# A change to a kernel

A Trainium2 kernel in Tile for eight cores. Each change is traced through the code before it is run; then its result is given, and at the end why.

## The inputs

From the reference program:

~~~python
kernel_name = 'mk_hybrid_d1_jaxref_r4_96247f'
~~~

The reference program's inputs, by name, type and shape, before any split over the cores:

~~~text
L0_attn_a_x: bfloat16 [16, 512, 256]
L0_attn_a_ln_gamma: bfloat16 [256]
L0_attn_a_ln_beta: bfloat16 [256]
L0_attn_a_Wq: bfloat16 [256, 256]
L0_attn_a_bq: bfloat16 [256]
L0_attn_a_Wk: bfloat16 [256, 256]
L0_attn_a_bk: bfloat16 [256]
L0_attn_a_Wv: bfloat16 [256, 256]
L0_attn_a_bv: bfloat16 [256]
L0_attn_a_Wo: bfloat16 [256, 256]
L0_attn_a_bo: bfloat16 [256]
L0_attn_b_Wq: bfloat16 [256, 256]
L0_attn_b_bq: bfloat16 [256]
L0_attn_b_Wk: bfloat16 [256, 256]
L0_attn_b_bk: bfloat16 [256]
L0_attn_b_Wv: bfloat16 [256, 256]
L0_attn_b_bv: bfloat16 [256]
L0_attn_b_Wo: bfloat16 [256, 256]
L0_attn_b_bo: bfloat16 [256]
L0_attn_b_pos_bias: bfloat16 [16, 1023]
L0_ffn_w_gate: bfloat16 [704, 256]
L0_ffn_w_up: bfloat16 [704, 256]
L0_ffn_w_down: bfloat16 [256, 704]
~~~

## The kernel

This version passes the check below. Parts that the changes do not touch are left out, as marked.

~~~python
import numpy as np
import ml_dtypes
import concourse.bass as bass
import concourse.tile as tile
from concourse import mybir
F32 = mybir.dt.float32
BF = mybir.dt.bfloat16
FP16 = mybir.dt.float16
U16 = mybir.dt.uint16
AF = mybir.ActivationFunctionType
ALU = mybir.AluOpType
AX = mybir.AxisListType
PSUM = bass.MemoryType.PSUM
D = 256
L = 512
# ... lines 16 to 18 left out
EPS = 1e-5
NEG = -1.0e9
PFX_A = "L0_attn_a_"
PFX_B = "L0_attn_b_"
# ... lines 23 to 26 left out
def _bf(a):
    return np.asarray(a, np.float32).astype(ml_dtypes.bfloat16)
def _consts():
    c = {}
    c["ident"] = _bf(np.eye(128))
    j64 = np.zeros((128, 64))
    for p in range(128):
        j64[p, 63 - p % 64] = 1.0
    c["j64"] = _bf(j64)
    neg = np.zeros((128, 2, 128))
    i64 = np.zeros((128, 64))
    for p in range(128):
        i64[p, p % 64] = 1.0
        for cc in range(2):
            neg[p, cc, : 64 * cc + p % 64] = NEG
    c["negm"] = _bf(neg.reshape(128, 256))
    c["i64"] = _bf(i64)
    dsel = np.zeros((128, 2, 4, 32))
    sel = np.zeros((128, 4, 2, 128))
    for q in range(4):
        for r in range(4):
            for cc in range(2):
                dsel[32 * r + 16, cc, q, cc * 16 + 4 * q + r] = 1.0
                sel[cc * 16 + 4 * q + r, q, cc, 32 * r : 32 * r + 16] = 1.0
    c["dsel"] = _bf(dsel.reshape(128, 256))
    c["sel"] = _bf(sel.reshape(128, 8 * 128))
    blk = np.zeros((128, 128))
    for p in range(128):
# ... lines 55 to 61 stand in the diff
    rope = np.concatenate([np.cos(fr).T[m], np.sin(fr).T[m]], axis=1).astype(np.float32)
# ... lines 63 to 87 stand in the diff
    nc = k.nc
# ... lines 89 to 159 stand in the diff
    return out
def prep_b(k, ins):
    nc, cp, sp = k.nc, k.const, k.prep
    k.wB = {}
    for n in ("Wq", "Wk", "Wv", "Wo"):
        t = sp.tile([128, 2, D], BF, name="rawB_" + n, tag="raw", bufs=4)
        src = ins[PFX_B + n]
        if n == "Wo":
            for kk in range(2):
                nc.sync.dma_start(
                    out=t[:, kk, :],
                    in_=src[:, :].rearrange("(b t) f -> t b f", t=16)[8 * kk : 8 * kk + 8],
                )
            tp = sp.tile([128, 2, 512], BF, name="padB_" + n, tag="wopad")
            nc.gpsimd.memset(tp[:], 0.0)
            for o in range(2):
                nc.gpsimd.tensor_copy(
                    tp[:, o, :].rearrange("p (h e) -> p h e", e=32)[:, :, 0:16], t[:, o, :].rearrange("p (h e) -> p h e", e=16)
                )
            nk = 4
        else:
            nc.sync.dma_start(out=t[:], in_=src[:, :].rearrange("(k p) f -> p k f", p=128))
            tp = sp.tile([128, 2, D], BF, name="permB_" + n, tag="perm")
            for o in range(2):
                nc.gpsimd.tensor_copy(tp[:, o, :].rearrange("p (t b) -> p t b", t=16), t[:, o, :].rearrange("p (b t) -> p t b", t=16))
            nk = 2
        pad = n in ("Wq", "Wk")
        wt = cp.tile([128, nk, 512 if pad else D], BF, name="wB_" + n)
        if pad:
            nc.gpsimd.memset(wt[:], 0.0)
# ... lines 190 to 196 stand in the diff
                    wt[:, kk, :].rearrange("p (h e) -> p h e", e=32)[:, :, 0:16], ps[:, kk, :].rearrange("p (h e) -> p h e", e=16)
                )
# ... lines 199 to 207 stand in the diff
    for i, n in enumerate(("bq", "bk")):
        pv = prow[:, i * 512 : (i + 1) * 512].rearrange("a (h e) -> a h e", e=32)
        nc.vector.tensor_copy(pv[:, :, 0:16], rows[:, i * D : (i + 1) * D].rearrange("a (h e) -> a h e", e=16))
        if n == "bk":
            nc.vector.memset(pv[:, :, 16:17], 1.0)
    k.bvB = cp.tile([1, D], BF, name="bvB")
    nc.sync.dma_start(out=k.bvB[:], in_=ins[PFX_B + "bv"][:].rearrange("(a f) -> a f", a=1))
# ... lines 215 to 221 stand in the diff
        t = cp.tile([128, 960], BF, name=f"T{c}")
        for g in range(2):
            src = bass.AP(base.tensor, base.offset + (4 * (c // 2) + c % 2 + 2 * g) * 1023, [[1, 64], [1, 960]])
            nc.sync.dma_start(out=t[64 * g : 64 * g + 64, :], in_=src)
        k.T.append(t)
def quant_w(k, src, P, C, N, nm):
    nc, sp = k.nc, k.prep
    nb = N // 16
    v = nc.vector
    ab = sp.tile([P, C, N], BF, name="qab" + nm)
    v.tensor_scalar(ab[:].bitcast(U16), src[:].bitcast(U16), 0x7FFF, None, ALU.bitwise_and)
    sc = sp.tile([P, C, nb], F32, name="qsc" + nm)
    v.tensor_reduce(sc[:], ab[:].rearrange("p c (b t) -> p c b t", t=16), AX.X, ALU.max)
    v.tensor_scalar(sc[:], sc[:], 1.0 / 6.0, 1e-12, ALU.mult, ALU.max)
    rs = sp.tile([P, C, nb], F32, name="qrs" + nm)
    v.reciprocal(rs[:], sc[:])
    v.tensor_scalar(rs[:], rs[:], 2.0**-14, None, ALU.mult)
    v.tensor_scalar(sc[:], sc[:], 2.0**14, None, ALU.mult)
    xs = sp.tile([P, C, N], FP16, name="qxs" + nm)
    out = sp.tile([P, C, N], BF, name="qout" + nm)
    for c in range(C):
        v.tensor_tensor(
            xs[:, c, :].rearrange("p (b t) -> p b t", t=16),
            src[:, c, :].rearrange("p (b t) -> p b t", t=16),
            rs[:, c, :].unsqueeze(2).to_broadcast([P, nb, 16]),
            ALU.mult,
        )
    q = ab[:].bitcast(U16)
    v.tensor_scalar(q, xs[:].bitcast(U16), -0.25, 1.0 / 512.0, ALU.add, ALU.mult)
    v.tensor_scalar(xs[:].bitcast(U16), q, 512.0, None, ALU.mult)
    for c in range(C):
        v.tensor_tensor(
            out[:, c, :].rearrange("p (t b) -> p b t", t=16),
            xs[:, c, :].rearrange("p (b t) -> p b t", t=16),
            sc[:, c, :].unsqueeze(2).to_broadcast([P, nb, 16]),
            ALU.mult,
        )
    return out
def load_ffn(k, ins):
    nc, sp = k.nc, k.prep
    pid = nc.sync.partition_id()
    k.rawgu = sp.tile([88, 2, D], BF, name="raw_gu")
    for w, n in enumerate(("gate", "up")):
        src = ins["L0_ffn_w_" + n][:, :].rearrange("(b c tt) f -> c tt b f", c=8, tt=2)
        for tt in range(2):
            nc.sync.dma_start(out=k.rawgu[tt * 44 : (tt + 1) * 44, w, :], in_=src[bass.ds(pid, 1), tt])
    k.rawd = sp.tile([32, 1, FF], BF, name="raw_d")
    src = ins["L0_ffn_w_down"][:, :].rearrange("(b c tt) f -> c tt b f", c=8, tt=2)
    for tt in range(2):
        nc.sync.dma_start(out=k.rawd[tt * 16 : (tt + 1) * 16, 0, :], in_=src[bass.ds(pid, 1), tt])
def prep_ffn(k):
    nc, cp, sp = k.nc, k.const, k.prep
# ... lines 274 to 282 stand in the diff
            o = w * 176 + kk * 88
            nc.tensor.transpose(ps[:, o : o + 88], qgu[:, w, kk * 128 : (kk + 1) * 128], k.ident[0:88, 0:88])
    for c in range(6):
        n = 128 if c < 5 else 64
# ... lines 287 to 296 stand in the diff
        inc = cc.remote_dma_broadcast_einops(k.wall[:], mine[:], remote_sem=recv, repeat="R p f -> S p R f")
        cc.wait_inc(recv, inc, acquire=[k.wall[:]])
def w_gu(k, w, kk, n0):
    o = w * 176 + kk * 88
    return k.wall[:, n0 // 88 : n0 // 88 + 4, o : o + 88]
def w_down(k, c, n):
    return k.wall[0:n, :, 352 + 32 * c : 384 + 32 * c]
# ... lines 304 to 316 stand in the diff
def transpose_in(k, src, xt, n0, eng):
    nc = k.nc
    n = src.shape[1]
# ... lines 320 to 326 stand in the diff
    else:
        nc.vector.tensor_copy(dst, ps[:])
def proj(k, xt, w, ch, name):
    nc = k.nc
    ps = mm_tile(k, [128, L], F32, name)
    for kk in range(2):
        nc.tensor.matmul(ps[:], lhsT=w[:, kk, ch * 128 : (ch + 1) * 128], rhs=xt[:, kk, :], start=kk == 0, stop=kk == 1)
    return ps
def proj_v(k, xt, wv, bv, vp):
    nc = k.nc
    for j in range(0, 4, 2):
        ps = mm_tile(k, [128, 2, D], F32, "pv")
        for jj in range(2):
            for kk in range(2):
                nc.tensor.matmul(
                    ps[:, jj, :],
                    lhsT=xt[:, kk, (j + jj) * 128 : (j + jj + 1) * 128],
                    rhs=wv[:, kk, :],
                    start=kk == 0,
                    stop=False,
                )
            nc.tensor.matmul(ps[:, jj, :], lhsT=k.ones[0:1, 0:128], rhs=bv[:], start=False, stop=True)
        nc.vector.tensor_copy(
            vp[:, j : j + 2, :].rearrange("p j (h e) -> p j h e", e=32)[:, :, :, 0:16],
            ps[:].rearrange("p j (h e) -> p j h e", e=16),
        )
def qk_a(k, st):
    nc = k.nc
    xt = st.xt
    q = k.work.tile([128, 2, L], BF, name="qA", tag="q")
    kt = k.work.tile([128, 4, 2, L], BF, name="kA", tag="k")
    kv = [kt[:, p] for p in range(4)]
    for ch in range(2):
        for i, n in enumerate(("Wq", "Wk")):
            p0 = proj(k, xt, k.wA[n], ch, "p0")
            t1 = k.work.tile([128, L], F32, name="rt1", tag="rt1")
            nc.vector.scalar_tensor_tensor(t1[:], p0[:], k.bA[:, 4 * i + ch : 4 * i + ch + 1], k.cosT, ALU.add, ALU.mult)
            p1 = proj(k, xt, k.wA[n + "r"], ch, "p1")
            t2 = k.work.tile([128, L], F32, name="rt2", tag="rt2")
            nc.vector.scalar_tensor_tensor(t2[:], p1[:], k.bA[:, 4 * i + 2 + ch : 4 * i + 3 + ch], k.sinT, ALU.add, ALU.mult)
            if n == "Wq":
                nc.gpsimd.tensor_tensor(q[:, ch, :], t1[:], t2[:], ALU.add)
            else:
                kr = k.work.tile([128, L], BF, name="kr", tag="kr")
# ... lines 371 to 377 stand in the diff
    xt = st.xt
    q = k.work.tile([128, 4, L], BF, name="qB", tag="q")
    kt = k.work.tile([128, 2, 4, L], BF, name="kB", tag="k")
    for c in range(4):
        p0 = mm_tile(k, [128, L], F32, "p0")
        for kk in range(2):
            nc.tensor.matmul(
                p0[:], lhsT=k.wB["Wq"][:, kk, c * 128 : (c + 1) * 128], rhs=xt[:, kk, :], start=kk == 0, stop=False, skip_group_check=True
# ... lines 386 to 399 stand in the diff
    nc = k.nc
    q0 = ih * HL
    if kind == "A":
        kc, qc = st.kv[2 * quad + p][:, ch], st.q[:, ch]
    else:
        kc, qc = st.kv[p][:, 2 * ch + quad], st.q[:, 2 * ch + quad]
    for c in range(2):
        for x in range(2):
            rows = slice(64 * x, 64 * x + 64)
            nc.tensor.matmul(
                s[64 * c : 64 * c + 64, x, i0:HL],
                lhsT=kc[rows, jb * 128 + 64 * c : jb * 128 + 64 * c + 64],
                rhs=qc[rows, q0 + i0 : q0 + HL],
                start=True,
                stop=kind == "A" and jb // 2 != ih,
                tile_position=(64 * x, 64 * c),
            )
    if kind == "A" and jb // 2 != ih:
        return
    for c in range(2):
        for x in range(2):
            rows = slice(64 * x, 64 * x + 64)
            if kind == "A":
                lhsT, rhs, w = k.i64[rows, :], k.negm[rows, 128 * c : 128 * c + 128], 128
            else:
                x0 = 448 - 128 * jb - 64 * c + q0
                lhsT, rhs, w = k.j64[rows, :], k.T[2 * (2 * ch + quad) + p][rows, x0 : x0 + HL], HL
            nc.tensor.matmul(
                s[64 * c : 64 * c + 64, x, i0 : i0 + w], lhsT=lhsT, rhs=rhs, start=False, stop=True, tile_position=(64 * x, 64 * c)
            )
def attention(k, kind, st, vp, ih):
    nc = k.nc
    nj = 2 * ih + 2 if kind == "A" else 4
    ob = k.work.tile([128, 4, HL], BF, name="ob", tag="ob")
    def pv(o, pt, ch, jb, i0):
        for quad in range(2):
            for r in range(4):
                h = ch * 8 + (4 * (r // 2) + 2 * quad + r % 2 if kind == "A" else 4 * quad + r)
                nc.tensor.matmul(
                    o[32 * r : 32 * r + 32, quad, i0:HL],
                    lhsT=vp[:, jb, 32 * h : 32 * h + 32],
                    rhs=pt[:, 4 * quad + r, i0:HL],
# ... lines 442 to 444 left out
                    skip_group_check=True,
                )
        if jb == nj - 1:
            nc.scalar.copy(ob[:, 2 * ch : 2 * ch + 2, :], o[:])
            if ch == 1:
                st.done[ih] = ob
    for ch in range(2):
        o = k.po.tile([128, 2, HL], F32, name="o")
        for jb in range(nj):
            i0 = max(0, jb * 128 - ih * HL) if kind == "A" else 0
            pt = k.ppool.tile([128, 8, HL], BF, name="pt")
            for quad in range(2):
                for p in range(2):
# ... lines 458 to 464 stand in the diff
                    k.pvq.append(lambda o=o, pt=pt, c=ch, j=jb, z=i0: pv(o, pt, c, j, z))
                yield
# ... lines 467 to 474 stand in the diff
    for c in range(2):
        for q in range(4):
            nc.tensor.matmul(den[:], lhsT=k.dsel[:, c, q, :], rhs=ob[:, q, c * 128 : (c + 1) * 128], start=n == 0, stop=n == 7)
            n += 1
# ... lines 479 to 484 stand in the diff
        for q in range(2):
            for c in range(2):
                nc.tensor.matmul(
# ... lines 488 to 500 stand in the diff
            nc.tensor.matmul(ps[:, i, :], lhsT=on[:, q, i * 128 : (i + 1) * 128], rhs=wo[:, q, :], start=q == 0, stop=False)
        nc.tensor.matmul(ps[:, i, :], lhsT=k.ones[0:1, 0:128], rhs=bo[:], start=False, stop=True)
# ... lines 503 to 533 stand in the diff
    st.res = k.resid.tile([128, 4, D], F32, name="resA", tag="r")
    for i in range(4):
        g.tensor_scalar(
            st.res[:, i, :].rearrange("p (t b) -> p t b", t=16),
            xin[:, i, :].rearrange("p (b t) -> p t b", t=16),
            r1[:, i : i + 1],
            nm[:, i : i + 1],
            ALU.mult,
            ALU.add,
        )
# ... lines 544 to 563 stand in the diff
    qp = k.qpool
    ab = qp.tile([128, n, width], BF, name="ab" + nm)
    nc.vector.tensor_scalar(ab[:].bitcast(U16), src[:].bitcast(U16), 0x7FFF, None, ALU.bitwise_and)
    wdt = width
    while wdt > nb:
        hf = wdt // 2
        nc.vector.tensor_tensor(ab[:, :, 0:hf], ab[:, :, 0:hf], ab[:, :, hf:wdt], ALU.max)
        wdt = hf
    sc = qp.tile([128, n, nb], F32, name="sc" + nm)
    nc.vector.tensor_scalar(sc[:], ab[:, :, 0:nb], post / 6.0, 1e-12, ALU.mult, ALU.max)
    rs = qp.tile([128, n, nb], F32, name="rs" + nm)
    nc.vector.reciprocal(rs[:], sc[:])
    rsb = qp.tile([128, n, nb], BF, name="rsb" + nm)
    nc.vector.tensor_scalar(rsb[:], rs[:], post * 2.0**-14, None, ALU.mult)
    scb = qp.tile([128, n, nb], BF, name="scb" + nm)
    nc.vector.tensor_scalar(scb[:], sc[:], 2.0**14, None, ALU.mult)
    xs = src[:].bitcast(FP16)
    def v4(t):
        return t.rearrange("p n (t b) -> p n t b", t=16)
    def bc(t):
        return t[:].unsqueeze(2).to_broadcast([128, n, 16, nb])
# ... lines 585 to 607 stand in the diff
            if tail:
                g = k.ps.tile([128, 2, L], F32, name="s")[:, 0, 0:352]
            else:
                g = mm_tile(k, [128, 352], F32, "g")[:, :]
            u = mm_tile(k, [128, 352], F32, "u")[:, :]
            for w, ps in ((0, g), (1, u)):
                for kk in range(2):
                    nc.tensor.matmul(
                        ps, lhsT=xt[:, kk, ii * 128 : (ii + 1) * 128], rhs=w_gu(k, w, kk, n0), start=kk == 0, stop=kk == 1
                    )
            if tail:
                sg = k.work.tile([128, 352], BF, name="sgt", tag="sg")
                nc.scalar.activation(sg[:], g, AF.Silu)
            else:
                th = k.work.tile([128, 352], F32, name="th", tag="th")
                nc.scalar.activation(th[:], g, AF.Tanh, scale=0.5)
# ... lines 624 to 669 stand in the diff
    k.tc, k.nc = tc, nc
    x = ins["L0_attn_a_x"]
# ... lines 672 to 678 stand in the diff
        tc.tile_pool(name="qpool", bufs=2) as k.qpool,
        tc.tile_pool(name="ps", bufs=2, space=PSUM) as k.ps,
        tc.tile_pool(name="po", bufs=1, space=PSUM) as k.po,
# ... lines 682 to 704 stand in the diff
            return t
        def epi_a(b, ih):
            if ih == 0:
                stage(b, "x1")
            yield from epilogue(k, st[b], ih, k.woA, k.boA, st[b].res, st[b].x1)
        def epi_b(b, ih):
            if ih == 0:
                stage(b, "x3")
            yield from epilogue(k, st[b], ih, k.wB["Wo"], k.boB, st[b].x2, st[b].x3)
        def ffn1(b, ih):
            if ih == 0:
                stage(b, "x2")
# ... lines 717 to 723 stand in the diff
                    d[:].rearrange("p (t b) -> p t b", t=16),
# ... lines 725 to 745 stand in the diff
    spans = ((0, 6), (6, 8))
    every = [nc.dram_tensor(f"every{n}", [128, 8, (b - a) * D], BF) for n, (a, b) in enumerate(spans)]
    def send(cc, n, sem):
        a, b = spans[n]
        mine = obf[:, a:b, :].rearrange("p i f -> p (i f)")
        return cc.remote_dma_broadcast_einops(every[n][:, :, :], mine, remote_sem=sem, repeat="R p f -> S p R f")
    def store(n):
        a, b = spans[n]
        for r in range(8):
            eng = nc.sync if r % 2 == 0 else nc.scalar
            eng.dma_start(out=o[r, :, a:b, :], in_=every[n][:, r, :].rearrange("p (i f) -> p i f", f=D))
    with tc.collective(replica_groups=[list(range(8))], shared_outs=[e[:, :, :] for e in every], sems=2) as cc:
        s0, s1 = cc.sems
        inc0 = send(cc, 0, s0)
        last()
        cc.wait_inc(s0, inc0, acquire=[every[0][:, :, :]])
        store(0)
        inc1 = send(cc, 1, s1)
        cc.wait_inc(s1, inc1, acquire=[every[1][:, :, :]])
        store(1)
~~~

## The check

Each version is built for the chip and then run in the instruction-level simulator with its race detector on. The run must end, and the outputs must be finite and agree with the reference within bounds. A version can fail by a data race, a semaphore race, a deadlock, NaN or inf, wrong values, a read of memory that it has not written, or a refusal by the build. The simulator fills memory that was never written with NaN and refuses most reads of bytes that still belong to an earlier tile. Tile gives a tile its slot at its first write; tiles of one tag take their slots in the order in which the code first writes them, while other ready work may be reordered; a deadlock over slots is found when the kernel is built.

## Change 1, to the kernel above

~~~diff
--- before.py
+++ after.py
@@ -55,7 +55,7 @@
         if p % 32 < 16:
             blk[p, p // 32 * 32 + 16] = -STAND_BETA * 4.0
     c["blk"] = _bf(blk)
-    c["ones"] = _bf(np.ones((128, L)))
+    c["ones"] = _bf(np.ones((128, 128)))
     inv = 1.0 / 10000.0 ** (np.arange(0, 16, 2, dtype=np.float32) / 16)
     fr = np.arange(L, dtype=np.float32)[:, None] * inv[None, :].astype(np.float32)
     m = (np.arange(128) % 16) // 2
@@ -63,25 +63,38 @@
     p = np.arange(128)
     masks = [(p // 16) % 4 == e for e in range(4)] + [(p // 32) % 2 == e for e in range(2)]
     masks = np.stack(masks, axis=1).astype(np.float32)
-    c["f32c"] = np.concatenate([rope, masks, -0.5 * np.ones((128, 4), np.float32)], axis=1)
+    c["rope"] = rope
+    c["small"] = np.concatenate([masks, -0.5 * np.ones((128, 4), np.float32)], axis=1)
     return c
 class Ctx:
     pass
 def load_consts(k):
     nc, cp = k.nc, k.const
     cs = _consts()
-    for name, arr in cs.items():
-        d = nc.inline_tensor(arr, name="cst_" + name)
-        t = cp.tile(list(arr.shape), F32 if arr.dtype == np.float32 else BF, name="c_" + name)
-        nc.scalar.dma_start(out=t[:], in_=d[:, :])
-        setattr(k, name, t)
-    k.dsel = k.dsel[:].rearrange("p (c q m) -> p c q m", c=2, q=4)
-    k.sel = k.sel[:].rearrange("p (q c m) -> p q c m", q=4, c=2)
-    k.cosT = k.f32c[:, 0:L]
-    k.sinT = k.f32c[:, L : 2 * L]
-    k.mA = [k.f32c[:, 2 * L + e : 2 * L + e + 1] for e in range(4)]
-    k.mB = [k.f32c[:, 2 * L + 4 + e : 2 * L + 5 + e] for e in range(2)]
-    k.mhalf = k.f32c[:, 2 * L + 6 : 2 * L + 10]
+    first = ("ident", "ones")
+    later = ("i64", "negm", "j64", "dsel", "sel", "blk")
+    for group, names in (("c0", first), ("c1", later)):
+        arr = np.concatenate([cs[n] for n in names], axis=1)
+        d = nc.inline_tensor(arr, name="cst_" + group)
+        t = cp.tile(list(arr.shape), BF, name=group)
+        k.loads[group] = lambda t=t, d=d: nc.scalar.dma_start(out=t[:], in_=d[:, :])
+        o = 0
+        for n in names:
+            w = cs[n].shape[1]
+            setattr(k, n, t[:, o : o + w])
+            o += w
+    for n in ("rope", "small"):
+        d = nc.inline_tensor(cs[n], name="cst_" + n)
+        t = cp.tile(list(cs[n].shape), F32, name=n)
+        k.loads[n] = lambda t=t, d=d: nc.scalar.dma_start(out=t[:], in_=d[:, :])
+        setattr(k, n, t)
+    k.dsel = k.dsel.rearrange("p (c q m) -> p c q m", c=2, q=4)
+    k.sel = k.sel.rearrange("p (q c m) -> p q c m", q=4, c=2)
+    k.cosT = k.rope[:, 0:L]
+    k.sinT = k.rope[:, L : 2 * L]
+    k.mA = [k.small[:, e : e + 1] for e in range(4)]
+    k.mB = [k.small[:, 4 + e : 5 + e] for e in range(2)]
+    k.mhalf = k.small[:, 6:10]
 def mm_tile(k, shape, dt, name):
     return k.pmm.tile(shape, dt, name=name, tag="mm")
 def row_to_col(k, dst_ap, row_ap):
@@ -89,71 +102,66 @@
     n = row_ap.shape[1] // 128
     ps = mm_tile(k, [128, n], F32, "r2c")
     for i in range(n):
-        nc.tensor.matmul(ps[:, i : i + 1], lhsT=row_ap[:, i * 128 : (i + 1) * 128], rhs=k.one32[:], start=True, stop=True)
+        nc.tensor.matmul(
+            ps[:, i : i + 1], lhsT=row_ap[:, i * 128 : (i + 1) * 128], rhs=k.ones[0:1, 0:1], start=True, stop=True
+        )
     nc.vector.tensor_copy(dst_ap, ps[:, :])
 def prep_a(k, ins):
     nc, cp, sp = k.nc, k.const, k.prep
-    w = {}
-    for n in ("Wq", "Wk", "Wv"):
-        t = sp.tile([128, 2, D], BF, name="raw_" + n, tag="raw", bufs=4)
-        nc.sync.dma_start(out=t[:], in_=ins[PFX_A + n][:, :].rearrange("(k p) o -> p k o", p=128))
-        w[n] = t
-    gam = sp.tile([128, 2], BF, name="gam")
-    bet = sp.tile([128, 2], BF, name="bet")
-    rows = sp.tile([1, 4 * D], BF, name="rowsA", tag="rows")
-    nc.scalar.dma_start(out=gam[:], in_=ins[PFX_A + "ln_gamma"][:].rearrange("(k p) -> p k", p=128))
-    nc.scalar.dma_start(out=bet[:], in_=ins[PFX_A + "ln_beta"][:].rearrange("(k p) -> p k", p=128))
-    for i, n in enumerate(("bq", "bk", "bv", "bo")):
-        nc.scalar.dma_start(out=rows[:, i * D : (i + 1) * D], in_=ins[PFX_A + n][:].rearrange("(a f) -> a f", a=1))
-    gam32 = sp.tile([128, 2], F32, name="gam32")
-    nc.vector.tensor_copy(gam32[:], gam[:])
-    k.one32 = cp.tile([1, 1], F32, name="one32")
-    nc.vector.memset(k.one32[:], 1.0)
     k.wA = {}
     for n in ("Wq", "Wk", "Wv"):
-        t = cp.tile([128, 2, D], BF, name="wA_" + n)
-        for kk in range(2):
-            if n == "Wq":
-                nc.vector.tensor_scalar(t[:, kk, :], w[n][:, kk, :], gam32[:, kk : kk + 1], 0.25, ALU.mult, ALU.mult)
-            else:
-                nc.vector.tensor_scalar(t[:, kk, :], w[n][:, kk, :], gam32[:, kk : kk + 1], None, ALU.mult)
-        k.wA[n] = t
-        if n != "Wv":
-            r = cp.tile([128, 2, D], BF, name="wAr_" + n)
-            tv = t[:].rearrange("p k (m two) -> p k m two", two=2)
-            rv = r[:].rearrange("p k (m two) -> p k m two", two=2)
-            nc.scalar.mul(rv[:, :, :, 0], tv[:, :, :, 1], -1.0)
-            nc.scalar.copy(rv[:, :, :, 1], tv[:, :, :, 0])
-            k.wA[n + "r"] = r
-    brow = sp.tile([1, 4 * D], F32, name="browA", tag="brow")
+        k.wA[n] = cp.tile([128, 2, D], BF, name="wA_" + n)
+    k.brow = sp.tile([1, 8, 128], BF, name="browA", tag="browA")
     k.bvA = cp.tile([1, D], BF, name="bvA")
-    for i, n in enumerate(("Wq", "Wk", "Wv")):
-        ps = mm_tile(k, [1, D], F32, "brow")
-        for kk in range(2):
-            nc.tensor.matmul(ps[:], lhsT=bet[:, kk : kk + 1], rhs=w[n][:, kk, :], start=kk == 0, stop=kk == 1)
-        if n == "Wv":
-            nc.vector.tensor_tensor(k.bvA[:], ps[:], rows[:, 2 * D : 3 * D], ALU.add)
-        else:
-            dst = brow[:, 2 * i * D : (2 * i + 1) * D]
-            rot = brow[:, (2 * i + 1) * D : (2 * i + 2) * D].rearrange("a (m two) -> a m two", two=2)
-            nc.vector.tensor_tensor(dst, ps[:], rows[:, i * D : (i + 1) * D], ALU.add)
-            if n == "Wq":
-                nc.vector.tensor_scalar(dst, dst, 0.25, None, ALU.mult)
-            dv = dst.rearrange("a (m two) -> a m two", two=2)
-            nc.vector.tensor_scalar(rot[:, :, 0], dv[:, :, 1], -1.0, None, ALU.mult)
-            nc.vector.tensor_copy(rot[:, :, 1], dv[:, :, 0])
-    k.bA = cp.tile([128, 8], F32, name="bA")
-    row_to_col(k, k.bA[:], brow[:, :])
+    k.gam = cp.tile([128, D], BF, name="gam")
+    k.bet = cp.tile([128, D], BF, name="bet")
+    def ld_w(n):
+        nc.sync.dma_start(out=k.wA[n][:], in_=ins[PFX_A + n][:, :].rearrange("(k p) o -> p k o", p=128))
+    def ld_row(dst, n):
+        nc.sync.dma_start(out=dst, in_=ins[PFX_A + n][:].rearrange("(a f) -> a f", a=1))
+    def ld_bcast(dst, n):
+        src = ins[PFX_A + n][:]
+        nc.scalar.dma_start(out=dst[:], in_=bass.AP(src.tensor, src.offset, [[0, 128], [1, D]]))
+    k.loads["small"]()
+    ld_bcast(k.gam, "ln_gamma")
+    ld_bcast(k.bet, "ln_beta")
+    k.loads["c0"]()
+    k.loads["rope"]()
+    for i, n in enumerate(("q", "k")):
+        ld_w("W" + n)
+        ld_row(k.brow[:, 4 * i : 4 * i + 2, :].rearrange("a c f -> a (c f)"), "b" + n)
+    ld_w("Wv")
+    ld_row(k.bvA[:], "bv")
+    k.loads["c1"]()
+def bias_a(k):
+    nc = k.nc
+    for n in ("Wq", "Wk"):
+        t = k.wA[n]
+        r = k.const.tile([128, 2, D], BF, name="wAr_" + n)
+        tv = t[:].rearrange("p k (m two) -> p k m two", two=2)
+        rv = r[:].rearrange("p k (m two) -> p k m two", two=2)
+        nc.scalar.mul(rv[:, :, :, 0], tv[:, :, :, 1], -1.0)
+        nc.gpsimd.tensor_copy(rv[:, :, :, 1], tv[:, :, :, 0])
+        k.wA[n + "r"] = r
+    v = k.brow[:].rearrange("a (i j c) (m two) -> a i j (c m) two", i=2, j=2, two=2)
+    nc.vector.tensor_scalar(v[:, :, 1, :, 0], v[:, :, 0, :, 1], -1.0, None, ALU.mult)
+    nc.vector.tensor_copy(v[:, :, 1, :, 1], v[:, :, 0, :, 0])
+    k.bA = k.const.tile([128, 8], F32, name="bA")
+    row_to_col(k, k.bA[:], k.brow[:].rearrange("a c f -> a (c f)"))
+def prep_wo(k, ins):
+    nc, cp, sp = k.nc, k.const, k.prep
     wo = sp.tile([128, 4, D], BF, name="raw_Wo", tag="wopad")
     nc.gpsimd.memset(wo[:], 0.0)
     src = ins[PFX_A + "Wo"][:, :].rearrange("(c x u p d) o -> x p d c u o", c=2, x=2, u=2, p=2)
     for r in range(4):
         for c in range(2):
             nc.sync.dma_start(out=wo[32 * r : 32 * r + 16, 2 * c : 2 * c + 2, :], in_=src[r // 2, r % 2][:, c])
+    bo = sp.tile([1, D], BF, name="rowboA")
+    nc.sync.dma_start(out=bo[:], in_=ins[PFX_A + "bo"][:].rearrange("(a f) -> a f", a=1))
     k.woA = cp.tile([128, 4, D], BF, name="woA")
     for q in range(4):
-        nc.scalar.copy(k.woA[:, q, :].rearrange("p (t b) -> p t b", t=16), wo[:, q, :].rearrange("p (b t) -> p t b", t=16))
-    k.boA = perm_row(k, "A", rows[:, 3 * D : 4 * D])
+        nc.gpsimd.tensor_copy(k.woA[:, q, :].rearrange("p (t b) -> p t b", t=16), wo[:, q, :].rearrange("p (b t) -> p t b", t=16))
+    k.boA = perm_row(k, "A", bo[:])
 def perm_row(k, tagn, row):
     out = k.const.tile([1, D], BF, name="bo" + tagn)
     k.nc.vector.tensor_copy(out[:].rearrange("a (t b) -> a t b", t=16), row.rearrange("a (b t) -> a t b", t=16))
@@ -190,7 +198,7 @@
         ps = mm_tile(k, [128, nk, D], BF, "wBt")
         for kk in range(nk):
             for o in range(2):
-                nc.tensor.transpose(ps[:, kk, o * 128 : (o + 1) * 128], tp[:, o, kk * 128 : (kk + 1) * 128], k.ident[:])
+                nc.tensor.transpose(ps[:, kk, o * 128 : (o + 1) * 128], tp[:, o, kk * 128 : (kk + 1) * 128], k.ident)
         if pad:
             for kk in range(2):
                 nc.vector.tensor_copy(
@@ -199,9 +207,9 @@
         else:
             nc.vector.tensor_copy(wt[:], ps[:])
         k.wB[n] = wt
-        yield
+        yield 0.4, 0.4, 1.0
     rows = sp.tile([1, 3 * D], BF, name="rowsB", tag="rowsB")
-    prow = sp.tile([1, 4 * D], F32, name="prowB", tag="brow")
+    prow = sp.tile([1, 4 * D], BF, name="prowB", tag="browB")
     nc.vector.memset(prow[:], 0.0)
     for i, n in enumerate(("bq", "bk", "bo")):
         nc.sync.dma_start(out=rows[:, i * D : (i + 1) * D], in_=ins[PFX_B + n][:].rearrange("(a f) -> a f", a=1))
@@ -215,7 +223,7 @@
     k.bB = cp.tile([128, 8], F32, name="bB")
     row_to_col(k, k.bB[:], prow[:, :])
     k.boB = perm_row(k, "B", rows[:, 2 * D : 3 * D])
-    yield
+    yield 0.4, 0.4, 1.0
     base = ins[PFX_B + "pos_bias"][:, :]
     k.T = []
     for c in range(8):
@@ -274,9 +282,9 @@
     mine = sp.tile([128, 544], BF, name="wmine")
     nc.gpsimd.memset(mine[:, 512:544], 0.0)
     qgu = quant_w(k, k.rawgu, 88, 2, D, "gu")
-    yield
+    yield 0.4, 0.4, 1.0
     qd = quant_w(k, k.rawd, 32, 1, FF, "d")
-    yield
+    yield 0.4, 0.4, 1.0
     ps = mm_tile(k, [128, 544], BF, "wt")
     for w in range(2):
         for kk in range(2):
@@ -287,10 +295,10 @@
         nc.tensor.transpose(ps[0:n, 352 + 32 * c : 384 + 32 * c], qd[:, 0, c * 128 : c * 128 + n], k.ident[0:32, 0:32])
     nc.scalar.copy(mine[:, 0:512], ps[:, 0:512])
     nc.scalar.copy(mine[0:64, 512:544], ps[0:64, 512:544])
-    yield
+    yield 0.4, 0.4, 1.0
     k.wall = cp.tile([128, 8, 544], BF, name="wall")
     share_weights(k, mine)
-    yield
+    yield 0.4, 0.4, 1.0
 def share_weights(k, mine):
     with k.tc.collective(replica_groups=[list(range(8))], shared_outs=[k.wall[:]], sems=1) as cc:
         (recv,) = cc.sems
@@ -304,13 +312,13 @@
 def ln_stats(k, tiles):
     nc = k.nc
     n = len(tiles)
-    st = k.small.tile([128, n, 6], F32, name="bnst")
-    mv = k.small.tile([128, n, 2], F32, name="bnmv")
+    st = k.sm.tile([128, n, 6], F32, name="bnst")
+    mv = k.sm.tile([128, n, 2], F32, name="bnmv")
     for i in range(n):
         nc.vector.bn_stats(st[:, i, :], tiles[i])
         nc.vector.bn_aggr(mv[:, i, :], st[:, i, :])
-    ve = k.small.tile([128, n], F32, name="bnve")
-    rstd = k.small.tile([128, n], F32, name="bnrs")
+    ve = k.sm.tile([128, n], F32, name="bnve")
+    rstd = k.sm.tile([128, n], F32, name="bnrs")
     nc.gpsimd.tensor_scalar(ve[:], mv[:, :, 1], EPS, None, ALU.add)
     nc.gpsimd.tensor_tensor(rstd[:], ve[:], k.mhalf[:, 0:n], ALU.pow)
     return mv, rstd
@@ -320,7 +328,7 @@
     ps = mm_tile(k, [128, 2, n * 128], BF, "tin")
     for i in range(n):
         for kk in range(2):
-            nc.tensor.transpose(ps[:, kk, i * 128 : (i + 1) * 128], src[:, i, kk * 128 : (kk + 1) * 128], k.ident[:])
+            nc.tensor.transpose(ps[:, kk, i * 128 : (i + 1) * 128], src[:, i, kk * 128 : (kk + 1) * 128], k.ident)
     dst = xt[:, :, n0 * 128 : (n0 + n) * 128]
     if eng == "act":
         nc.scalar.copy(dst, ps[:])
@@ -371,7 +379,7 @@
                 nc.gpsimd.tensor_tensor(kr[:], t1[:], t2[:], ALU.add)
                 for p in range(4):
                     nc.vector.tensor_scalar(kv[p][:, ch, :], kr[:], k.mA[p], None, ALU.mult)
-            yield
+            yield 0.9, 1.4, 0.0
     st.q, st.kv = q, kv
 def qk_b(k, st):
     nc = k.nc
@@ -386,14 +394,15 @@
             )
         sq = k.work.tile([128, L], BF, name="sq", tag="sq")
         nc.scalar.activation(sq[:], p0[:], AF.Square, bias=k.bB[:, c : c + 1])
-        nc.tensor.matmul(p0[:], lhsT=k.blk[:], rhs=sq[:], start=False, stop=True, skip_group_check=True)
-        nc.vector.tensor_scalar(q[:, c, :], p0[:], k.bB[:, c : c + 1], 0.25, ALU.add, ALU.mult)
         p1 = proj(k, xt, k.wB["Wk"], c, "p1")
         kr = k.work.tile([128, L], BF, name="kr", tag="kr")
         nc.scalar.activation(kr[:], p1[:], AF.Identity, bias=k.bB[:, 4 + c : 5 + c])
         for p in range(2):
             nc.vector.tensor_scalar(kt[:, p, c, :], kr[:], k.mB[p], None, ALU.mult)
-        yield
+        yield 0.9, 0.0, 0.6
+        nc.tensor.matmul(p0[:], lhsT=k.blk, rhs=sq[:], start=False, stop=True, skip_group_check=True)
+        nc.vector.tensor_scalar(q[:, c, :], p0[:], k.bB[:, c : c + 1], 0.25, ALU.add, ALU.mult)
+        yield 0.3, 0.4, 0.0
     st.q, st.kv = q, [kt[:, p] for p in range(2)]
 HL = L // 2
 def scores(k, kind, st, s, ch, jb, ih, i0, quad, p):
@@ -458,7 +467,7 @@
                     s = k.ps.tile([128, 2, L], F32, name="s")
                     scores(k, kind, st, s, ch, jb, ih, i0, quad, p)
                     b = 4 * quad + p
-                    nc.scalar.activation(pt[:, b : b + 3 : 2, i0:HL], s[:, :, i0:HL], AF.Exp)
+                    nc.scalar.activation(pt[:, b : b + 3 : 2, i0:HL], s[:, :, i0:HL], AF.Exp, scale=0.25 if kind == "A" else 1.0)
                 if quad == 0 and k.pvq:
                     k.pvq.pop(0)()
                 if quad == 1:
@@ -467,8 +476,10 @@
 def flush(k):
     while k.pvq:
         k.pvq.pop(0)()
-def normalise(k, st, ih):
-    nc = k.nc
+def epilogue(k, st, ih, wo, bo, res, dst):
+    nc = k.nc
+    while st.done[ih] is None:
+        yield None
     ob = st.done[ih]
     den = mm_tile(k, [32, 128], F32, "den")
     n = 0
@@ -479,6 +490,7 @@
     rdb = k.work.tile([32, 128], BF, name="rdb", tag="rdb")
     with nc.allow_low_precision("bf16 softmax normaliser"):
         nc.vector.reciprocal(rdb[:], den[:])
+    yield 0.5, 0.9, 0.4
     on = k.work.tile([128, 4, HL], BF, name="on", tag="on")
     for ch in range(2):
         rb = mm_tile(k, [128, 2, HL], F32, "rb")
@@ -488,13 +500,7 @@
                     rb[:, q, c * 128 : (c + 1) * 128], lhsT=k.sel[0:32, 2 * ch + q, c, :], rhs=rdb[:], start=True, stop=True
                 )
         nc.vector.tensor_tensor(on[:, 2 * ch : 2 * ch + 2, :], ob[:, 2 * ch : 2 * ch + 2, :], rb[:], ALU.mult)
-    return on
-def epilogue(k, st, ih, wo, bo, res, dst):
-    nc = k.nc
-    while st.done[ih] is None:
-        yield
-    on = normalise(k, st, ih)
-    yield
+    yield 0.5, 1.2, 0.3
     ps = mm_tile(k, [128, 2, D], F32, "op")
     for i in range(2):
         for q in range(4):
@@ -503,31 +509,40 @@
     sl = slice(2 * ih, 2 * ih + 2)
     nc.vector.tensor_tensor(dst[:, sl, :], ps[:], res[:, sl, :], ALU.add)
     st.done[ih] = None
-    yield
 def pro_a(k, b, st):
     nc = k.nc
     xin = k.xin[b]
-    mv, rstd = ln_stats(k, [xin[:, i, :] for i in range(4)])
-    t = k.small.tile([128, 4], F32, name="lt")
-    r12 = k.small.tile([128, 4], F32, name="lr12")
-    r1 = k.small.tile([128, 4], F32, name="lr1")
-    nm = k.small.tile([128, 4], F32, name="lnm")
     g = nc.gpsimd
-    g.tensor_tensor(t[:], rstd[:], rstd[:], ALU.mult)
-    g.tensor_tensor(t[:], t[:], mv[:, :, 1], ALU.mult)
-    g.tensor_scalar(t[:], t[:], EPS, None, ALU.add)
+    sts = k.sm.tile([128, 4, 6], F32, name="bnst")
+    mv = k.sm.tile([128, 4, 2], F32, name="bnmv")
+    for i in range(4):
+        nc.vector.bn_stats(sts[:, i, :], xin[:, i, :])
+        nc.vector.bn_aggr(mv[:, i, :], sts[:, i, :])
+    t = k.sm.tile([128, 4], F32, name="lt")
+    r12 = k.sm.tile([128, 4], F32, name="lr12")
+    g.tensor_scalar(t[:], mv[:, :, 1], 1.0 + EPS, EPS * EPS, ALU.mult, ALU.add)
     g.tensor_tensor(r12[:], t[:], k.mhalf, ALU.pow)
-    g.tensor_tensor(r12[:], r12[:], rstd[:], ALU.mult)
+    xg = k.work.tile([128, 4, D], F32, name="xgA", tag="xg", bufs=1)
     xh = k.work.tile([128, 4, D], BF, name="xhA", tag="xh")
     for i in range(4):
-        nc.vector.tensor_scalar(xh[:, i, :], xin[:, i, :], mv[:, i, 0:1], r12[:, i : i + 1], ALU.subtract, ALU.mult)
-    yield
+        nc.vector.scalar_tensor_tensor(xg[:, i, :], xin[:, i, :], mv[:, i, 0:1], k.gam[:], ALU.subtract, ALU.mult)
+    for i in range(4):
+        nc.vector.scalar_tensor_tensor(xh[:, i, :], xg[:, i, :], r12[:, i : i + 1], k.bet[:], ALU.mult, ALU.add)
+    yield 0.0, 5.0, 1.5
     st.xt = k.work.tile([128, 2, L], BF, name="xtA", tag="xt")
     transpose_in(k, xh, st.xt, 0, "act")
-    yield
+    if b == 0:
+        bias_a(k)
+    yield 0.5, 0.0, 1.3
     yield from qk_a(k, st)
     proj_v(k, st.xt, k.wA["Wv"], k.bvA, k.vp[b])
-    yield
+    yield 1.0, 1.2, 0.2
+    ve = k.sm.tile([128, 4], F32, name="lve")
+    rstd = k.sm.tile([128, 4], F32, name="lrs")
+    r1 = k.sm.tile([128, 4], F32, name="lr1")
+    nm = k.sm.tile([128, 4], F32, name="lnm")
+    g.tensor_scalar(ve[:], mv[:, :, 1], EPS, None, ALU.add)
+    g.tensor_tensor(rstd[:], ve[:], k.mhalf, ALU.pow)
     g.tensor_scalar(r1[:], rstd[:], 1.0, None, ALU.add)
     g.tensor_tensor(nm[:], mv[:, :, 0], rstd[:], ALU.mult)
     g.tensor_scalar(nm[:], nm[:], -1.0, None, ALU.mult)
@@ -544,20 +559,24 @@
 def ln_perm(k, x, ih, nm):
     nc = k.nc
     mv, rstd = ln_stats(k, [x[:, 2 * ih + i, :] for i in range(2)])
-    xh = k.work.tile([128, 2, D], BF, name="xh" + nm, tag="xh2")
+    xh = k.work.tile([128, 2, D], BF, name="xh" + nm, tag="xh" + nm)
     for i in range(2):
         nc.vector.tensor_scalar(xh[:, i, :], x[:, 2 * ih + i, :], mv[:, i, 0:1], rstd[:, i : i + 1], ALU.subtract, ALU.mult)
     return xh
 def pro_b(k, b, st):
+    while not st.x2done[0]:
+        yield None
     st.xt = k.work.tile([128, 2, L], BF, name="xtB", tag="xt")
     for ih in range(2):
+        while not st.x2done[ih]:
+            yield None
         xh = ln_perm(k, st.x2, ih, "B")
-        yield
+        yield 0.0, 1.5, 1.6
         transpose_in(k, xh, st.xt, 2 * ih, "dve")
-        yield
+        yield 0.25, 0.3, 0.4
     yield from qk_b(k, st)
     proj_v(k, st.xt, k.wB["Wv"], k.bvB, k.vp[b])
-    yield
+    yield 1.0, 1.2, 0.0
 def quant_act(k, src, n, width, nm, post=1.0):
     nc = k.nc
     nb = width // 16
@@ -585,23 +604,16 @@
     nc.vector.tensor_tensor(v4(xs), v4(src[:]), bc(rsb), ALU.mult)
     nc.vector.tensor_scalar(src[:].bitcast(U16), src[:].bitcast(U16), MAGIC, MAGIC, ALU.add, ALU.subtract)
     xq = ab
-    for i in range(n):
-        nc.gpsimd.tensor_tensor(
-            xq[:, i, :].rearrange("p (t b) -> p t b", t=16),
-            xs[:, i, :].rearrange("p (t b) -> p t b", t=16),
-            scb[:, i, :].unsqueeze(1).to_broadcast([128, 16, nb]),
-            ALU.mult,
-        )
+    nc.vector.tensor_tensor(v4(xq[:]), v4(xs), bc(scb), ALU.mult)
     return xq
 def ffn_gen(k, x, ih, emit, tail=False):
     nc = k.nc
     xh = ln_perm(k, x, ih, "F")
-    yield
     xq = quant_act(k, xh, 2, D, "x")
-    yield
+    yield 0.7, 4.2, 1.8
     xt = k.work.tile([128, 2, HL], BF, name="xtF", tag="xtf")
     transpose_in(k, xq, xt, 0, "dve")
-    yield
+    yield 0.25, 0.35, 0.4
     h = k.qpool.tile([128, 2, FF], BF, name="h")
     for ii in range(2):
         for n0 in range(0, FF, 352):
@@ -624,46 +636,34 @@
                 sg = k.work.tile([128, 352], F32, name="sg", tag="sg")
                 nc.vector.scalar_tensor_tensor(sg[:], th[:], 1.0, g, ALU.add, ALU.mult)
             nc.vector.tensor_tensor(h[:, ii, n0 : n0 + 352], sg[:], u, ALU.mult)
-            yield
+            if ii == 0 or n0 == 0:
+                yield 0.65, 0.5 if tail else 0.9, 0.0
     hq = quant_act(k, h, 2, FF, "h", post=1.0 if tail else 0.5)
-    yield
+    yield 0.65, 4.8, 0.8
+    hts = []
     for ii in range(2):
         ps = mm_tile(k, [128, 6, 128], BF, "ht")
         for c in range(6):
             n = 128 if c < 5 else 64
-            nc.tensor.transpose(ps[0:n, c, :], hq[:, ii, c * 128 : c * 128 + n], k.ident[:])
-        ht = k.work.tile([128, 6, 128], BF, name="htT", tag="ht")
+            nc.tensor.transpose(ps[0:n, c, :], hq[:, ii, c * 128 : c * 128 + n], k.ident)
+        ht = k.work.tile([128, 6, 128], BF, name="htT", tag="ht", bufs=4)
         nc.scalar.copy(ht[:, 0:5, :], ps[:, 0:5, :])
         nc.scalar.copy(ht[0:64, 5, :], ps[0:64, 5, :])
-        yield
+        hts.append(ht)
+        yield 0.4, 0.0, 0.8 * ii
+    for ii, ht in enumerate(hts):
         d = mm_tile(k, [128, D], F32, "dn")
         for c in range(6):
             n = 128 if c < 5 else 64
             nc.tensor.matmul(d[:], lhsT=ht[0:n, c, :], rhs=w_down(k, c, n), start=c == 0, stop=c == 5)
         emit(2 * ih + ii, d)
-        yield
+        yield 0.7, 0.35, 0.0
 def run(gen):
     for _ in gen:
         pass
 def chain(*gens):
     for g in gens:
         yield from g
-def merge(main, n_main, other, n_other):
-    i = j = 0
-    live = True
-    for _ in main:
-        i += 1
-        while live and j * n_main < i * n_other:
-            try:
-                next(other)
-                j += 1
-            except StopIteration:
-                live = False
-    if live:
-        k = 0
-        for _ in other:
-            k += 1
-            assert k < 1000
 def kernel(tc, ins, outs):
     nc = tc.nc
     k = Ctx()
@@ -672,7 +672,7 @@
     with (
         tc.tile_pool(name="const", bufs=1) as k.const,
         tc.tile_pool(name="prep", bufs=1) as k.prep,
-        tc.tile_pool(name="small", bufs=3) as k.small,
+        tc.tile_pool(name="sm", bufs=3) as k.sm,
         tc.tile_pool(name="work", bufs=2) as k.work,
         tc.tile_pool(name="resid", bufs=5) as k.resid,
         tc.tile_pool(name="ppool", bufs=3) as k.ppool,
@@ -682,23 +682,27 @@
         tc.tile_pool(name="pmm", bufs=3, space=PSUM) as k.pmm,
     ):
         k.pvq = []
+        k.loads = {}
         k.xin = []
         for b in range(2):
-            t = k.const.tile([128, 4, D], BF, name=f"xin{b}")
-            nc.sync.dma_start(out=t[:], in_=x[b].rearrange("(i p) f -> p i f", p=128))
-            k.xin.append(t)
+            k.xin.append(k.const.tile([128, 4, D], BF, name=f"xin{b}"))
         load_consts(k)
+        def ld_x(b):
+            nc.sync.dma_start(out=k.xin[b][:], in_=x[b].rearrange("(i p) f -> p i f", p=128))
+        ld_x(0)
+        prep_a(k, ins)
+        ld_x(1)
+        load_ffn(k, ins)
         k.vp = []
         for b in range(2):
             t = k.const.tile([128, 4, 512], BF, name=f"vp{b}")
             nc.gpsimd.memset(t[:], 1.0)
             k.vp.append(t)
-        prep_a(k, ins)
-        load_ffn(k, ins)
         obf = k.const.tile([128, 8, D], BF, name="obf")
         st = [Ctx(), Ctx()]
         for s_ in st:
             s_.done = [None, None]
+            s_.x2done = [False, False]
         def stage(b, name):
             t = k.resid.tile([128, 4, D], F32, name=name, tag="r")
             setattr(st[b], name, t)
@@ -717,7 +721,8 @@
             def emit(i, d):
                 nc.vector.tensor_tensor(st[b].x2[:, i, :], d[:], st[b].x1[:, i, :], ALU.add)
             yield from ffn_gen(k, st[b].x1, ih, emit)
-        def ffn2(b, ih, tail=False):
+            st[b].x2done[ih] = True
+        def ffn2(b, ih):
             def emit(i, d):
                 nc.vector.tensor_tensor(
                     obf[:, 4 * b + i, :].rearrange("p (b t) -> p t b", t=16),
@@ -725,21 +730,90 @@
                     st[b].x3[:, i, :].rearrange("p (t b) -> p t b", t=16),
                     ALU.add,
                 )
-            yield from ffn_gen(k, st[b].x3, ih, emit, tail)
+            yield from ffn_gen(k, st[b].x3, ih, emit, b == 1 and ih == 1)
         def att(kind, b, ih):
             return attention(k, kind, st[b], k.vp[b], ih)
-        run(pro_a(k, 0, st[0]))
-        merge(att("A", 0, 0), 8, pro_a(k, 1, st[1]), 10)
-        merge(att("A", 0, 1), 16, chain(prep_ffn(k), epi_a(0, 0), prep_b(k, ins)), 14)
-        merge(att("A", 1, 0), 8, chain(epi_a(0, 1), ffn1(0, 0)), 16)
-        merge(att("A", 1, 1), 16, chain(ffn1(0, 1), pro_b(k, 0, st[0])), 22)
-        merge(att("B", 0, 0), 16, chain(epi_a(1, 0), epi_a(1, 1), ffn1(1, 0)), 20)
-        merge(att("B", 0, 1), 16, chain(ffn1(1, 1), pro_b(k, 1, st[1])), 22)
-        merge(att("B", 1, 0), 16, chain(epi_b(0, 0), epi_b(0, 1), ffn2(0, 0)), 20)
-        merge(att("B", 1, 1), 16, chain(ffn2(0, 1), epi_b(1, 0), ffn2(1, 0)), 30)
-        flush(k)
-        run(epi_b(1, 1))
-        gather(k, outs, obf, lambda: run(ffn2(1, 1, True)))
+        def half(epi, ffn, b, ih):
+            return chain(epi(b, ih), ffn(b, ih))
+        fa = [[Stream(half(epi_a, ffn1, b, ih), True) for ih in range(2)] for b in range(2)]
+        fb = [[Stream(half(epi_b, ffn2, b, ih), True) for ih in range(2)] for b in range(2)]
+        pb = [Stream(pro_b(k, b, st[b])) for b in range(2)]
+        prep = Stream(chain(prep_ffn(k), prep_b(k, ins)))
+        pa1 = Stream(pro_a(k, 1, st[1]))
+        with tc.manual_schedule(engines={mybir.EngineType.PE}):
+            run(pro_a(k, 0, st[0]))
+            prep_wo(k, ins)
+            sched = Sched(
+                k,
+                [
+                    (att("A", 0, 0), ()),
+                    (att("A", 0, 1), ()),
+                    (att("A", 1, 0), (pa1,)),
+                    (att("A", 1, 1), ()),
+                    (att("B", 0, 0), (prep, pb[0])),
+                    (att("B", 0, 1), ()),
+                    (att("B", 1, 0), (pb[1],)),
+                    (att("B", 1, 1), ()),
+                ],
+                [pa1, prep, *fa[0], pb[0], *fa[1], pb[1], *fb[0], *fb[1]],
+            )
+            sched.run()
+            flush(k)
+            sched.finish(fb[0])
+        gather(k, outs, obf, lambda: sched.finish(fb[1]))
+class Stream:
+    def __init__(self, gen, limited=False):
+        self.gen, self.limited = gen, limited
+        self.ready, self.done = 0.0, False
+class Sched:
+    MAIN_PE, MAIN_ACT = 0.65, 0.96
+    def __init__(self, k, mains, streams):
+        self.k, self.mains, self.streams = k, mains, streams
+        self.pe = self.dve = self.act = 0.0
+    def eligible(self):
+        out, limited = [], 0
+        for s in self.streams:
+            if s.done:
+                continue
+            if s.limited:
+                limited += 1
+                if limited > 2:
+                    continue
+            out.append(s)
+        return out
+    def step(self, s):
+        self.pe = max(self.pe, s.ready)
+        try:
+            r = next(s.gen)
+        except StopIteration:
+            s.done = True
+            return True
+        if r is None:
+            s.ready = self.pe + 0.5
+            return False
+        pe, dve, extra = r
+        self.pe += pe
+        if dve:
+            self.dve = max(self.pe, self.dve) + dve
+            s.ready = self.dve + extra
+        else:
+            s.ready = self.pe + extra
+        return True
+    def finish(self, needs):
+        idle = 0
+        while not all(s.done for s in needs):
+            s = min(self.eligible(), key=lambda s: s.ready)
+            idle = 0 if self.step(s) else idle + 1
+            assert idle < 100, "streams blocked"
+    def run(self):
+        for main, needs in self.mains:
+            self.finish(needs)
+            for _ in main:
+                self.pe = max(self.pe + self.MAIN_PE, self.act - self.MAIN_ACT)
+                self.act = max(self.act, self.pe) + self.MAIN_ACT
+                for s in self.eligible():
+                    if s.ready <= self.pe:
+                        self.step(s)
 def gather(k, outs, obf, last):
     nc, tc = k.nc, k.tc
     o = outs[0][:, :, :].rearrange("a (i p) f -> (a i) p f", p=128).rearrange("(r i) p f -> r p i f", r=8)
~~~

### Trace

1. The diff, in order.
- `_consts`: `ones` shrinks to [128,128]; `f32c` is split into `rope` and `small`.
- `load_consts`: tiles `c0`, `c1`, `rope`, `small`, with DMAs deferred to `k.loads`.
- `row_to_col`: rhs becomes `k.ones[0:1, 0:1]`.
- `prep_a`, `bias_a`, `prep_wo`: raw weights go straight into `wA`; gamma and beta are broadcast; `brow` is BF [1,8,128].
- `prep_b`, `prep_ffn`: yields carry costs; `prow` is BF.
- `ln_stats`: the pool is renamed `sm`.
- `qk_b`: `p0` (PSUM tag "mm") is held over a yield.
- `attention`: Exp gets a scale.
- `epilogue` absorbs `normalise`.
- `pro_a`: tag "xg", bufs=1, and new LN arithmetic.
- `pro_b`: gated by `x2done`.
- `quant_act`: the last multiply moves to Vector.
- `ffn_gen`: "ht" has bufs=4, and both transposes precede both down projections.
- `kernel`: `merge` is replaced by `Sched` with manual PE order, and `gather` is called after `sched.finish(fb[0])`.

2. Constants. `c0` is 256 columns. `c1` is 64+256+64+256+1024+128 = 1792. `dsel` and `sel` are rearranged from slices of width 256 and 1024, which match. Are all four loads issued? `prep_a` calls `small`, `c0`, `rope` and `c1` before the first reader. The remaining `k.ones[0:1, 0:128]` fits in 128 columns. Closed.

3. Bias row. `ld_row` writes chunks 0,1 and 4,5. In `v`, i has stride 512, j 256, c 128 and m 2 with 64 steps, so (c m) is one stride-2 run of 128. `v[:, :, 1, :, 0]` and `v[:, :, 1, :, 1]` fill chunks 2,3 and 6,7. All 8 chunks are written before `row_to_col`, and the readers `4 * i + ch` and `4 * i + 2 + ch` agree. Both matmul operands are BF.

4. LN arithmetic. The old r12 is (v+e)^-1/2 times (v/(v+e)+e)^-1/2, which is (v(1+e)+e²)^-1/2. The new `t` is exactly v(1+EPS)+EPS². Gamma and beta now enter `xh`, so raw weights and raw biases are right. The dropped 0.25 on Wq and its bias returns as `scale=0.25` for kind A. The mask becomes -2.5e8, whose exp is still 0. Values agree.

5. `small` against a pool of that name: the pool is now `k.sm` and every printed `tile` call uses it. `k.mhalf` is `small[:, 6:10]` of width 10. Closed.

6. `p0` over a yield: could three "mm" slots fill? A step between may hold g and u (two tiles) besides `p0`. Both are released by ScalarE/VectorE reads that need no later matmul, and slots come from a free pool. No cycle is seen.

7. Generator state. `epi_a(1, 0)` reads `st[1].res` at its first step, and that is set at the end of `pa1`. `fa[1][0]` is eligible only once `fa[0][0]` is done. That stream's modelled chain is about 26 and starts after A(0,0), around 8. `pa1` needs about 20 from zero and is forced before A(1,0). `epi_b(0, 0)` needs `k.boB`; `prep` is short and runs from the start. `epi_b` cannot take an A-phase `done`, since the limit of two admits `fb[0][0]` only after `fa[0][0]` has cleared it.

8. Reuse of q, k and `vp`. `qB` of batch 0 needs both `x2done`, hence `done[1]`, which is set after the last A(0,1) scores. The same holds for batch 1. `ob` with bufs=2: the fifth half needs the third one's epilogue; `pb[0]` forces `fa[0]` to finish, so `fa[1][0]` is eligible at the first yields of B(0,0), while the fifth `ob` is written around the eighth. Likely fine, dependent on the cost model.

9. The end of the kernel. The lines are `sched.run()`, `flush(k)`, `sched.finish(fb[0])`, then `gather(..., lambda: sched.finish(fb[1]))`. `fb[0]` holds batch 0, halves 0 and 1. `ffn2` writes `obf[:, 4 * b + i, :]` with i = 2*ih+ii: `fb[0]` writes rows 0..3, `fb[1][0]` rows 4,5 and `fb[1][1]` rows 6,7. In `gather`, spans[0] = (0, 6), and `inc0 = send(cc, 0, s0)` reads `obf[:, 0:6, :]` before `last()`. Rows 4 and 5 therefore need `fb[1][0]` to be complete at that point. The old code merged `ffn2(1, 0)` before `gather`; the new finish list does not name it.

10. Could `fb[1][0]` have finished by itself inside `sched.run()`? Its `done[0]` is set by the last pv of B(1,0), popped in the first trip of B(1,1). Its chain by the yields is:
- epilogue 1.8 + 2.0
- first quantisation 6.7
- transpose 1.0
- three gate/up yields, 4.65
- second quantisation 6.25
- transposes 0.4 + 1.2
- two down steps of 1.05 each.

The sum is about 26, with the two emits in the last two of 12 yields.

11. Time available. B(1,1) has 16 yields (nj=4, 2 ch, 2 quads). The main stream alone paces 0.96 per yield, about 15.4. If PE-bound, 16 × 0.65 = 10.4, plus `fb[1][0]`'s own PE cost of at most 6.75, plus what is left of `fb[0][1]`, at most 6.75. That is below 24 even at the extreme, and that extreme also queues about 15 of `fb[0][1]`'s DVE cost in front. The row 4 emit needs about 24 of unhindered chain after the first trip, and row 5 one step more. So at the last yield `fb[1][0]` is still near its second quantisation or transposes.

12. Does `sched.finish(fb[0])` drive it further? `fb[0][1]` became ready one attention half earlier. The loop stops as soon as both `fb[0]` streams are done and is empty if they already are. It may step `fb[1][0]` a few times, but does not wait for it.

13. Does Tile repair this? Dependencies follow traced order. The broadcast is traced before the emits to rows 4 and 5, so those writes become later writes ordered behind the read, not producers. No other printed line writes `obf`; it has no memset, and it is a const tile in a bufs=1 pool. The first broadcast reads 2 × 256 BF elements per partition that nothing has written. The second span (6, 8) never carries rows 4,5, so the bytes are not sent again.

14. Weighing. The surest fault is the first `send`: it reads rows 4 and 5 of `obf` before any write, fixed by the tracing order on every schedule. The remaining risk is slot pressure on `ob` or "mm", which would be a deadlock at build and looks unlikely. The unwritten bytes are NaN in the simulator, so the failure may instead be named as NaN in the output. The cause is a read of never-written memory, and that is the forecast.

Verdict before the run: it reads memory that it has not written, or goes out of bounds (chance of passing: 7 in 100).

### Result

The version was refused by the build.

~~~text
ValueError: Not enough space for pool "qpool" with 15.875 kb per partition, max_allocated=0 in MemoryType.SB. There was 11.90625 kb per partition left
Pool allocated at kernel.py:679
~~~

## Trying a fix

`qpool` asks for 15.875 kB (16256 bytes) per partition and 11.90625 kB (12192) is left, so 4064 bytes are missing. Its own tiles did not grow. The pools opened before it did: in `work`, `xgA` under the new tag "xg" adds 4096, "ht" with `bufs=4` 3072, and the split of "xh2" 2048. The `xgA` line alone covers the shortfall. A repair must supply 4064 bytes. The half-precision route would round `xg`; fewer "ht" slots would starve two interleaved streams. Two rows at a time, `xg` is 2048 bytes, exactly a slot of "rt1", idle in that phase. Behind this refusal stands the fault of steps 9 to 13: `send` reads rows 4 and 5 of `obf` untraced; `fb[1][0]` must be finished first.

~~~diff
--- before.py
+++ after.py
@@ -523,10 +523,11 @@
     g.tensor_scalar(t[:], mv[:, :, 1], 1.0 + EPS, EPS * EPS, ALU.mult, ALU.add)
     g.tensor_tensor(r12[:], t[:], k.mhalf, ALU.pow)
-    xg = k.work.tile([128, 4, D], F32, name="xgA", tag="xg", bufs=1)
     xh = k.work.tile([128, 4, D], BF, name="xhA", tag="xh")
-    for i in range(4):
-        nc.vector.scalar_tensor_tensor(xg[:, i, :], xin[:, i, :], mv[:, i, 0:1], k.gam[:], ALU.subtract, ALU.mult)
-    for i in range(4):
-        nc.vector.scalar_tensor_tensor(xh[:, i, :], xg[:, i, :], r12[:, i : i + 1], k.bet[:], ALU.mult, ALU.add)
+    for j in range(0, 4, 2):
+        xg = k.work.tile([128, 2, D], F32, name="xgA", tag="rt1")
+        for i in range(j, j + 2):
+            nc.vector.scalar_tensor_tensor(xg[:, i - j, :], xin[:, i, :], mv[:, i, 0:1], k.gam[:], ALU.subtract, ALU.mult)
+        for i in range(j, j + 2):
+            nc.vector.scalar_tensor_tensor(xh[:, i, :], xg[:, i - j, :], r12[:, i : i + 1], k.bet[:], ALU.mult, ALU.add)
     yield 0.0, 5.0, 1.5
     st.xt = k.work.tile([128, 2, L], BF, name="xtA", tag="xt")
@@ -760,5 +761,5 @@
             sched.run()
             flush(k)
-            sched.finish(fb[0])
+            sched.finish([*fb[0], fb[1][0]])
         gather(k, outs, obf, lambda: sched.finish(fb[1]))
 class Stream:
~~~

The tag "xg" goes and frees 4096 bytes, so 16288 stand against 16256, 32 to spare, and no SBUF pool opens later. "rt1" gains first writes only before each batch's projections, and its readers wait for no later matmul. The longer finish list traces the emits to rows 4 and 5 before the first `send`. What remains is slot pressure on `ob` or "mm" under the manual PE order, never yet reached by the build. Chance of passing: 66 in 100.

The patched version passed the check.

The run confirms that the patched version fits and passes; it was not run on a chip. The patch cures the overflow and keeps the change, though `xg` is built in halves that share "rt1". The longer finish list gives up overlap between `fb[1][0]` and the first broadcast, and no run tested it alone. "`fb[1][0]` must be finished first" is too strong: a first span ending at row 4 would do. That fewer "ht" slots would starve two streams was not shown; going back to two frees only 3,072 bytes, which is short of 4,064 by itself.

## Why change 1 failed

A pool takes, for each tag, its largest tile padded to 32 bytes times its buffers, and all SBUF pools open together must fit in the partition. The tiles' shapes fix this, whatever the order. Before the change 3,936 bytes were spare; it adds 8,000 net, `k.gam` and `k.bet` among them. For `obf` the rule is apart: Tile makes a read wait only for writes traced before it, and the old merge traced rows 4 and 5 first.

On a chip. The build refuses this version, so no program exists and nothing reaches a chip.

The trace in hindsight. Step 1 listed `xg` with bufs=1 and "ht" with bufs=4, yet no step added up SBUF; the fit was assumed. Step 14 is therefore wrong to leave only slot pressure on `ob` or "mm" as the remaining risk at build, and the forecast of a read of unwritten memory missed the refusal that came first. The printed shapes give, in bytes per partition: const 66,176, prep 24,768, sm 1,152, work 75,776, resid 20,480, ppool 12,288. That is 200,640, and 216,896 with "qpool". The Trainium skill's SBUF page gives about 208 KiB usable, 212,992 bytes, so the overflow was visible. The message implies 212,832 bytes in all, 160 fewer, so a fit that close to the limit cannot be decided from the page's figure.

Steps 9 to 14 name a second fault, rows 4 and 5 sent too early. It was never run by itself: the build stopped first, and the patched version, whose finish list names `fb[1][0]`, mended it together with the overflow. Step 11's bound is thin: 10.4 + 6.75 + 6.75 = 23.9 against 24, and it leaves out a mix with ScalarE pacing. "Every schedule" in step 14 leans on it. The slot pressure that steps 6, 8 and 14 weigh brought no deadlock in the patched version.

To carry over. When a change adds or enlarges tiles, splits a tag or raises `bufs`, sum every SBUF pool in bytes, each tag padded and multiplied by its buffers, against the roughly 208 KiB usable before tracing order. A short-lived tile no larger than an existing tag's slots can share them without new space, but its first write then waits for a free slot of that tag.
